# A change to a kernel

A Trainium2 kernel in raw Bass. Each change is traced through the code before it is run; then its result is given, and at the end why.

## The inputs

From the reference program:

~~~python
kernel_name = 'mk_adaln_d1_jaxref_r8_9651f8'
~~~

The reference program's inputs, by name, type and shape:

~~~text
L0_attn_x: float32 [16, 256, 128]
L0_attn_Wq: float32 [128, 128]
L0_attn_bq: float32 [128]
L0_attn_Wk: float32 [128, 128]
L0_attn_bk: float32 [128]
L0_attn_Wv: float32 [128, 128]
L0_attn_bv: float32 [128]
L0_attn_Wo: float32 [128, 128]
L0_attn_bo: float32 [128]
L0_attn_W1: float32 [128, 512]
L0_attn_b1: float32 [512]
L0_attn_W2: float32 [512, 128]
L0_attn_b2: float32 [128]
L0_attn_g1: float32 [128]
L0_attn_beta1: float32 [128]
L0_attn_g2: float32 [128]
L0_attn_beta2: float32 [128]
L0_ffn_W_r: float32 [128, 128]
L0_ffn_W_k: float32 [128, 128]
L0_ffn_W_v: float32 [128, 128]
L0_ffn_mu_r: float32 [128]
L0_ffn_mu_k: float32 [128]
L0_c: float32 [16, 128]
L0_wmod: float32 [128, 768]
~~~

## The kernel

This version passes the check below. Parts that the changes do not touch are left out, as marked.

~~~python
from contextlib import ExitStack
import numpy as np
import concourse.bass as bass
from concourse import mybir
F32 = mybir.dt.float32
BF16 = mybir.dt.bfloat16
ALU = mybir.AluOpType
ACT = mybir.ActivationFunctionType
S, L, D = 16, 256, 128
NC = L // 128
H, DH = 16, 8
FF = 4
# ... lines 13 to 17 left out
G1, BETA1, MU, B1, BQ, B2, G2, BETA2, BO, COLS = (S + i for i in (0, 1, 2, 4, 8, 9, 10, 11, 12, 15))
CA, CB, SAMCA, SB, MOVE, KEEP, FIRST, SHIFT, ROW, KINDS = 0, 1, 2, 3, 4, 6, 8, 10, 11, 12
G_ROW, GB_ROW, GATE_ROW = range(3)
R_W, K_W = range(2)
DIRECT = 2
BV_PARTS = ((2, 8), (8, 16))
GM_PARTS = ((0, 2), (2, 6), (6, 11), (11, 16))
LAST = S - 1
def build(nc, a, out, scratch):
    with ExitStack() as ctx:
# ... lines 28 to 31 left out
        banks = [ctx.enter_context(nc.psum_tensor(f"bank{i}", [128, 512], F32)) for i in range(8)]
        kqvo = sb("kqvo", [128, 4, D])
        wk, wq, wv, wo = (kqvo[:, i, :] for i in range(4))
        w12 = sb("w12", [128, 2, FF * 128])
        w1, w2 = w12[:, 0, :], w12[:, 1, :].rearrange("p (f d) -> p f d", f=FF)
        mix_w = sb("mix_w", [128, 3, D])
        wrT, wkT, wvT = (mix_w[:, i, :] for i in range(3))
        cols = sb("cols", [128, COLS])
# ... lines 40 to 45 left out
        ones3 = sb("ones3", [128, 128], BF16)
        bq_col = sb("bq_col", [128, 1])
        b1_cols = sb("b1_cols", [128, FF])
        beta1_b2 = sb("beta1_b2", [128, 1])
        neg1 = sb("neg1", [128, 1])
# ... lines 51 to 57 left out
        raw_mod = sb("raw_mod", [128, 4 * S])
        warm = sb("warm", [128, 128])
        mod_rows = sb("mod_rows", [S, 3, D])
        bv_rows = sb("bv_rows", [S, D])
# ... lines 62 to 66 left out
        bias_parts = sb("bias_parts", [128, D], BF16)
        x_all = sb("x_all", [128, S * NC, D])
        bv_row = sb("bv_row", [128, S, D])
        gm_rows = sb("gm_rows", [128, S, 3, D])
        n1 = [sb(f"n1_{p}", [128, NC, D]) for p in range(2)]
        hT = [sb(f"hT{p}", [128, L]) for p in range(2)]
        exp_k = sb("exp_k", [128, NC, D])
        k_sb = sb("k_sb", [128, NC, D])
        exp_q = sb("exp_q", [128, L])
        relu_q = sb("relu_q", [128, L])
        qT = sb("qT", [128, L])
        a_sb = sb("a_sb", [128, D])
        wv_mod = [sb(f"wv_mod{p}", [128, D]) for p in range(2)]
        wv_plus = [sb(f"wv_plus{p}", [128, D + H]) for p in range(2)]
        mean_r, shift_n1, one_pair = (sb(n, [128, NC]) for n in ("mean_r", "shift_n1", "one_pair"))
# ... lines 82 to 86 left out
        ny = sb("ny", [128, NC, D])
        x1T = sb("x1T", [128, L])
        hid = sb("hid", [128, FF, L])
# ... lines 90 to 109 left out
        NORMS = ("n1", "ny", "z", "n3", "end")
# ... lines 111 to 113 left out
        rstd = {n: sb(f"rstd_{n}", [128, NC]) for n in NORMS}
        x_in = [sem(f"x_in{i}") for i in range(4)]
        cols_loaded, kq_loaded = sem("cols_loaded"), sem("kq_loaded")
        wmod_loaded = [sem(f"wmod_loaded{i}") for i in range(2)]
        wvo_loaded, w12_loaded, mix_loaded = map(sem, ("wvo_loaded", "w12_loaded", "mix_loaded"))
# ... lines 119 to 123 left out
        const_pool, const_dve = sem("const_pool"), sem("const_dve")
        tanh_c_ok, silu_ok = sem("tanh_c_ok"), sem("silu_ok")
        warm_ok, gates_turned, rows_ok, raw_ok = map(sem, ("warm_ok", "gates_turned", "rows_ok", "raw_ok"))
        cols_mm, bv_mm, bias_mm, b1_mm = map(sem, ("cols_mm", "bv_mm", "bias_mm", "b1_mm"))
        bq_ok, b1_ok = sem("bq_ok"), sem("b1_ok")
        parts, cols_ok, bv_ok = sem("parts"), sem("cols_ok"), sem("bv_ok")
        gate_ok, shift_cols, pad_ok = sem("gate_ok"), sem("shift_cols"), sem("pad_ok")
        direct_mm, direct_ok = sem("direct_mm"), sem("direct_ok")
# ... lines 132 to 134 left out
        (hT_ok, x1T_ok, expk_ok, expq_ok, attT_ok, hida_ok, hidb_ok, keep_ok, a_ok, tanh_ok, reluk_ok, ksq_ok) = map(
            sem, ("hT_ok x1T_ok expk_ok expq_ok attT_ok hida_ok hidb_ok keep_ok a_ok tanh_ok reluk_ok "
                 "ksq_ok").split())
# ... lines 138 to 148 left out
        mean_ok, shift_n1_ok, xb_ok, wvg_ok, out_ok, wvp_ok = map(sem, "mean_ok shift_n1_ok xb_ok wvg_ok out_ok wvp_ok".split())
# ... lines 150 to 153 left out
        def chunked(bank):
            return bank[:, 0:NC * D].rearrange("p (c d) -> p c d", c=NC)
# ... lines 156 to 158 left out
        def live(s):
            return 0 <= s < S
        def draining(t):
            return t >= S
# ... lines 163 to 168 left out
        def hidden_bank(t):
            return banks[3] if draining(t) else banks[6]
        def need(eng, signal, count, most=S):
            count = min(count, most)
            if count > 0:
                eng.wait_ge(signal, count)
        block = ctx.enter_context(nc.Block())
        @block.sync
        def _(sp):
# ... lines 178 to 187 left out
            def load_bv(i):
                first, end = BV_PARTS[i]
                sp.dma_start(bv_row[:, first:end, :],
                             scratch["bv"][first:end, :].unsqueeze(0).broadcast_to([128, end - first, D])).then_inc(bv_in[i], 16)
            def load_gm(i):
                first, end = GM_PARTS[i]
# ... lines 194 to 217 left out
        def _(act):
            act.dma_start(cols[:, :], a["cols"]).then_inc(cols_loaded, 16)
            act.wait_ge(const_dve, 2)
            nc.scalar.activation(table_load[:, :], neg1[:, :], ACT.Tanh)
            act.dma_start(bias3[:, :], a["bk"].rearrange("(a d) -> a d", a=1).broadcast_to([3, D])).then_inc(bias_loaded, 16)
            act.wait_ge(cols_loaded, 16)
            nc.scalar.activation(tanh_c[:, :], cols[:, 0:S], ACT.Tanh, scale=0.5).then_inc(tanh_c_ok, 1)
            act.wait_ge(pad_ok, 1)
            act.dma_start(bv_pad[0:1, :], a["bv"].rearrange("(a d) -> a d", a=1)).then_inc(bv_loaded, 16)
            def take_n1(s):
                need(act, aks_mm, s - 1)
                need(act, shift_n1_ok, s + 1)
                if s < 5:
                    act.wait_ge(x_in[(0, 1, 2, 2, 3)[s]], 16)
                for c in range(NC):
                    last = nc.scalar.activation(n1[s % 2][:, c, :], x_all[:, NC * s + c, :], ACT.Identity,
                                                scale=rstd["n1"][:, c:c + 1], bias=shift_n1[:, c:c + 1])
# ... lines 235 to 243 stand in the diff
                need(act, attT_mm, s + 1)
                nc.scalar.activation(attT[:, :], banks[0][:, 0:L], ACT.Copy).then_inc(attT_ok, 1)
            def keep_first(s):
                nc.scalar.activation(keepT[:, :, 0:1], modT[:, FIRST:FIRST + 2, s:s + 1], ACT.Copy)
# ... lines 248 to 266 stand in the diff
                    if sc == 0:
                        act.wait_ge(shift_cols, 2)
                    keep_first(sc)
# ... lines 270 to 307 stand in the diff
                    need(act, reluk_ok, sc + 1)
                    nc.scalar.activation(ksqT[:, :], relu_k[:, :], ACT.Square).then_inc(ksq_ok, 1)
                    need(act, prod_ok, sc)
                    need(act, r_mm, sc + 1)
# ... lines 312 to 324 stand in the diff
                act.wait_ge(relu_signal, count)
                nc.scalar.activation(square[:, part], relu[:, part], ACT.Square).then_inc(signal, 1)
            s13, s14 = LAST - 2, LAST - 1
            whole, c0, c1 = slice(0, L), slice(0, 128), slice(128, L)
            act.wait_ge(x1T_mm, S)
            nc.scalar.activation(x1T[:, :], banks[7][:, 0:L], ACT.Identity, scale=cols[:, G1:G1 + 1],
                                 bias=beta1_b2[:, :]).then_inc(x1T_ok, 1)
            def hidden_of_last(f):
                act.wait_ge((w1a_mm, w1b_mm)[f // 2], S + f % 2)
                nc.scalar.activation(hid[:, f, :], banks[(7, 3, 0, 4)[f]][:, 0:L], ACT.Relu,
                                     bias=b1_cols[:, f:f + 1]).then_inc(hid_last, 1)
            def h2_of(s, tile, signal):
                act.wait_ge(h2T_mm, s + 1)
                nc.scalar.activation(tile[:, 1:1 + L], banks[2][:, 0:L], ACT.Identity, scale=mod_col(CB, s),
                                     bias=mod_col(SB, s)).then_inc(signal, 1)
# ... lines 340 to 344 left out
            for c in range(NC):
                last = nc.scalar.activation(n3[:, c, :], x2[s14 % 3][:, c, :], ACT.Identity, scale=rstd["n3"][:, c:c + 1],
                                            bias=shift_n3[:, c:c + 1])
# ... lines 348 to 354 left out
            def h2_of_last(c):
                act.wait_ge(h2T_last[c], 1)
                nc.scalar.activation(h2[1][:, 1 + c * 128:1 + (c + 1) * 128], banks[(7, 3)[c]][:, 0:128], ACT.Identity,
                                     scale=mod_col(CB, LAST), bias=mod_col(SB, LAST)).then_inc(h2_ok[1], 1)
# ... lines 359 to 361 left out
            def tanh_of_last(c):
                act.wait_ge(r_last[c], 1)
                nc.scalar.activation(tanh_last[:, c, :], banks[(4, 1)[c]][:, c * D:(c + 1) * D], ACT.Tanh,
                                     scale=0.5).then_inc(tanh_last_ok[c], 1)
# ... lines 366 to 380 left out
        def _(pool):
# ... lines 382 to 397 left out
            pool.wait_ge(const_dve, 5)
            def norm_scale(name, count):
                need(pool, mv_ok[name], count)
                nc.gpsimd.tensor_tensor(vare[name][:, :], mv[name][:, :, 1], eps[:, :], ALU.add).then_inc(vare_ok[name], 1)
# ... lines 402 to 404 left out
                nc.gpsimd.tensor_tensor(rstd[name][:, :], vare[name][:, :], power[:, :], ALU.pow).then_inc(rstd_ok[name], 1)
            def first_scale(s):
                norm_scale("n1", s + 1)
                need(pool, rstd_ok["n1"], s + 1)
                nc.gpsimd.tensor_tensor(mean_r[:, :], mv["n1"][:, :, 0], rstd["n1"][:, :], ALU.mult).then_inc(mean_ok, 1)
                need(pool, mean_ok, s + 1)
                need(pool, n1_ok, s)
                nc.gpsimd.tensor_tensor(shift_n1[:, :], one_pair[:, :], mean_r[:, :], ALU.subtract).then_inc(shift_n1_ok, 1)
            def plus_row(s):
                need(pool, wvm_ok, s - 1)
                need(pool, kv_mm, s - 1)
                if s == DIRECT:
                    pool.wait_ge(const_pool, 9)
# ... lines 418 to 424 stand in the diff
                pool.wait_ge(gate_ok, 1)
# ... lines 426 to 431 stand in the diff
                pool.wait_ge(cols_loaded, 16)
                nc.gpsimd.tensor_tensor(gate_cols[:, G_ROW:GB_ROW + 1, :], gates[:, 0:1, :].broadcast_to([128, 2, S]),
                                        cols[:, G2:G2 + 2].unsqueeze(2).broadcast_to([128, 2, S]), ALU.mult)
                nc.gpsimd.tensor_scalar(gate_cols[:, GATE_ROW, :], gates[:, 1, :], 0.5, None, ALU.mult).then_inc(gate_ok, 1)
            def gate_weights(s):
                need(pool, v_mm, s - 3)
                pool.wait_ge(gm_in[part_of(GM_PARTS, s)], 16)
                nc.gpsimd.tensor_tensor(gate_tile(s)[:, :], wvT, gm_rows[:, s, GATE_ROW, :], ALU.mult).then_inc(wvg_ok, 1)
            def x_plus_shift(s, tile):
                pool.wait_ge(gm_in[part_of(GM_PARTS, s)], 16)
                nc.gpsimd.tensor_tensor(tile[:, :, :], x_all[:, NC * s:NC * (s + 1), :],
                                        gm_rows[:, s, GB_ROW:GB_ROW + 1, :].broadcast_to([128, NC, D]),
                                        ALU.add).then_inc(xb_ok, 1)
            def take_out(s):
                need(pool, stored[s % 2], 16 * (s // 2), 16 * S)
                need(pool, prod_ok, s + 1)
# ... lines 448 to 453 stand in the diff
                    gate_columns()
                if live(t - 4) and t < S:
                    if sc == 0:
                        pool.wait_ge(mix_loaded, 16)
                    gate_weights(sc)
                if t == MIX_AT:
                    pool.wait_ge(mix_loaded, 16)
                    pool.wait_ge(cols_loaded, 16)
                    nc.gpsimd.tensor_tensor(mix_now[:, :, :], mix_w[:, 0:2, :],
                                            cols[:, MU:MU + 2].unsqueeze(2).broadcast_to([128, 2, D]),
                                            ALU.mult).then_inc(mixw_ok, 1)
# ... lines 465 to 469 left out
                y_first = t == S
# ... lines 471 to 500 left out
            first, second = slice(0, 1), slice(1, 2)
# ... lines 502 to 510 left out
        def _(dve):
# ... lines 512 to 521 left out
            def norm_stats(name, source):
                for c in range(NC):
                    ins = nc.vector.bn_stats(stats[name][:, c, :], source(c))
                ins.then_inc(stats_ok[name], 1)
            def norm_mv(name, count=None):
                if count is not None:
                    dve.wait_ge(const_dve, 1)
                    need(dve, stats_ok[name], count)
                for c in range(NC):
                    ins = nc.vector.bn_aggr(mv[name][:, c, :], stats[name][:, c, :])
                ins.then_inc(mv_ok[name], 1)
# ... lines 533 to 538 left out
            def x_chunk(t):
                return lambda c: x_all[:, NC * t + c, :]
# ... lines 541 to 552 left out
            nc.vector.tensor_tensor(bq_col[:, :], cols[:, BQ:BQ + 1], banks[6][:, 0:1], ALU.subtract).then_inc(bq_ok, 1)
            dve.wait_ge(bias_loaded, 16)
            nc.vector.scalar_tensor_tensor(bias_k[:, :], bias3[:, :], 1.0, banks[6][0:3, D:2 * D], ALU.add,
                                           ALU.subtract).then_inc(parts, 1)
            def bias_part(i):
                source = rest if i else bias_k
                dve.wait_ge(parts, 2 + 2 * i)
                nc.vector.tensor_copy(high[i][:, :], source[:, :]).then_inc(parts, 1)
                dve.wait_ge(parts, 3 + 2 * i)
                dest = bias_parts[0:3, :] if i else rest[:, :]
                nc.vector.scalar_tensor_tensor(dest, high[i][:, :], part_mask[:, i:i + 1], source[:, :], ALU.mult,
                                               ALU.add).then_inc(parts, 1)
            bias_part(0)
            dve.wait_ge(cols_mm, 1)
            nc.vector.tensor_scalar(modT[:, CA, :], banks[1][:, 0:S], 1.0, None, ALU.add).then_inc(cols_ok, 1)
            dve.wait_ge(cols_ok, 1)
            nc.vector.scalar_tensor_tensor(modT[:, SHIFT, :], banks[1][:, S:2 * S], cols[:, BO:BO + 1], modT[:, CA, :], ALU.add,
                                           ALU.subtract)
# ... lines 571 to 584 stand in the diff
                dve.wait_ge(cols_ok, 4)
                for i in range(2):
                    mu = cols[:, MU + i:MU + i + 1]
                    nc.vector.tensor_scalar(modT[:, FIRST + i, :], modT[:, SB, :], mu, None, ALU.mult)
# ... lines 589 to 614 left out
            def step_end(t):
                sd, sc = t - 2, t - 4
# ... lines 617 to 630 left out
            def mix_half(i, s):
                need(dve, (keep_ok, keepk_ok)[i], s + 1)
                nc.vector.scalar_tensor_tensor(mixT[:, i, :], banks[2][:, 0:L], modT[:, MOVE + i, s:s + 1],
                                               keepT[:, i, :], ALU.mult, ALU.add).then_inc((mix_ok, mixk_ok)[i], 1)
            def step(t):
                sa, sb_, sd, sp_, sc = t, t - 1, t - 2, t - 3, t - 4
# ... lines 637 to 641 left out
                def q_elu():
                    need(dve, expq_ok, sa + 1)
                    nc.vector.scalar_tensor_tensor(qT[:, :], exp_q[:, :], 1.0, relu_q[:, :], ALU.min,
                                                   ALU.add).then_inc(q_ok, 1)
                def attention():
                    need(dve, rden_ok, sb_ + 1)
                    for c in range(NC):
                        last = nc.vector.tensor_tensor(att[:, c, :].rearrange("p (h d) -> p h d", h=H),
                                                       u[:, c, 0:D].rearrange("p (h d) -> p h d", h=H),
                                                       rden[:, c, :].unsqueeze(2).broadcast_to([128, H, DH]), ALU.mult)
                    last.then_inc(att_ok, 1)
                y_first = t == S
# ... lines 654 to 668 stand in the diff
                    need(dve, den_ok, sb_ + 1)
                    nc.vector.reciprocal(rden[:, :, :], den[:, :, :]).then_inc(rden_ok, 1)
                if t == S:
                    attention()
                if draining(t):
# ... lines 674 to 677 left out
                if live(t - 1) and not draining(t):
                    attention()
                if live(t):
                    need(dve, expk_ok, sa + 1)
# ... lines 682 to 687 stand in the diff
                        y_stats()
                        norm_mv("ny", sb_ + 1)
                    middle(sp_)
                    if y_first:
# ... lines 692 to 700 stand in the diff
                if live(t - 3):
                    norm_mv("n3", sp_ + 1)
                if t < 3:
                    q_elu()
                if t == 0:
                    direct_weights(1)
# ... lines 707 to 713 stand in the diff
                if live(t - 1) and not y_first and t != 1:
                    norm_mv("ny", sb_ + 1)
                if t == S:
                    gated(sc)
                if live(t - 3) and not y_first:
                    take_n3(t)
                if live(t):
                    if t == 0:
                        dve.wait_ge(const_pool, 9)
# ... lines 723 to 728 stand in the diff
                    dve.wait_ge(b1_mm, 1)
                    nc.vector.tensor_tensor(b1_cols[:, :], cols[:, B1:B1 + FF], banks[6][:, 0:FF], ALU.subtract).then_inc(b1_ok, 1)
            steps(step)
# ... lines 732 to 737 left out
            def vare_of(name, part, count):
                dve.wait_ge(mv_ok[name], count)
                nc.vector.tensor_scalar(vare[name][:, part], mv[name][:, part, 1], EPS_LN, None, ALU.add).then_inc(vare_last, 1)
# ... lines 741 to 807 left out
        def _(pe):
            pe.wait_ge(warm_ok, 1)
            def keep_warm(count):
                for _ in range(count):
                    nc.tensor.matmul(banks[7][:, 0:128], warm[:, :], warm[:, :], start=True, stop=True)
            keep_warm(WARM)
            def modulation_columns(bank, chunks, first=0):
                for i, chunk in enumerate(chunks, first):
                    last = nc.tensor.matmul(bank[:, i * S:(i + 1) * S], wmod[:, chunk * D:(chunk + 1) * D], siluT[:, :],
                                            start=True, stop=True)
                return last
            pe.wait_ge(kq_loaded, 16)
            pe.wait_ge(cols_loaded, 16)
            nc.tensor.matmul(banks[6][:, 0:1], wq, cols[:, BO:BO + 1], start=True, stop=True)
            nc.tensor.matmul(banks[6][0:3, D:2 * D], cols[:, BO:BO + 3], wk, start=True, stop=True).then_inc(bias_mm, 1)
            keep_warm(1)
            pe.wait_ge(silu_ok, 2)
# ... lines 825 to 850 stand in the diff
            def direct_row(s):
                pe.wait_ge(cols_ok, 3)
                pe.wait_ge(wvo_loaded, 16)
                pe.wait_ge(bv_loaded, 16)
                dest = banks[2][:, s * D:(s + 1) * D]
                nc.tensor.matmul(dest, modT[:, ROW, s:s + 1].broadcast_to([128, 128]), wv, start=True, stop=False)
                nc.tensor.matmul(dest, part128[:, :], bv_pad[:, :], start=False, stop=True).then_inc(direct_mm, 1)
            def transpose_in(bank, tile, signal):
                for c in range(NC):
                    last = nc.tensor.transpose(bank[:, c * 128:(c + 1) * 128], tile[:, c, :], ident[:, :])
                last.then_inc(signal, 1)
            def residual_into(bank, tileT, c):
                return nc.tensor.matmul(bank[:, c * D:(c + 1) * D], tileT[:, c * 128:(c + 1) * 128], ident[:, :],
                                        start=(c == 0), stop=False, is_transpose=True)
            def feed_forward_out(f0, f1):
                for f in range(f0, f1):
                    for c in range(NC):
                        last = nc.tensor.matmul(banks[6][:, c * D:(c + 1) * D], hid[:, f, c * 128:(c + 1) * 128], w2[:, f, :],
                                                start=False, stop=(f == FF - 1 and c == NC - 1))
                return last
# ... lines 871 to 875 left out
            def attention_transposes(s):
                need(pe, att_ok, s + 1)
                need(pe, hT_ok, s + 2)
                need(pe, reluk_ok, s - 3)
                transpose_in(banks[0], att, attT_mm)
            def output_product(s):
                need(pe, attT_ok, s + 1)
                need(pe, ny_ok, s)
                if s == 0:
                    pe.wait_ge(raw_ok, 1)
                for c in range(NC):
                    residual_into(banks[1], hT[s % 2], c)
                    last = nc.tensor.matmul(banks[1][:, c * D:(c + 1) * D], attT[:, c * 128:(c + 1) * 128], wo,
                                            start=False, stop=(c == NC - 1))
                last.then_inc(y_mm, 1)
            def attention_product(s):
                if live(s):
                    need(pe, kvs_ok, s + 1)
                    need(pe, q_ok, s + 1)
                    if s == LAST:
                        need(pe, ny_ok, s)
                    for c in range(NC):
                        last = nc.tensor.matmul(attention_bank(s)[:, c * (D + H):(c + 1) * (D + H)],
                                                qT[:, c * 128:(c + 1) * 128], kvs[:, :], start=True, stop=True)
                    last.then_inc(u_mm, 1)
            def mix_products(t):
                sc = t - 4
                if live(t - 4):
# ... lines 904 to 907 left out
                    nc.tensor.matmul(banks[0][:, 0:L], wkT, mixT[:, 1, :], start=True, stop=True).then_inc(kk_mm, 1)
                    need(pe, mix_ok, sc + 1)
                    need(pe, k_ok, sc + 5)
                    for c in range(NC):
# ... lines 912 to 940 stand in the diff
                    n3_transposes(t)
# ... lines 942 to 1018 stand in the diff
                    need(pe, q_ok, sc + 5)
                    need(pe, prod_ok, sc)
                    for c in range(NC):
# ... lines 1022 to 1036 stand in the diff
                return slice(c * 128, (c + 1) * 128)
            def hidden_of_last(f):
                return nc.tensor.matmul(banks[(7, 3, 0, 4)[f]][:, 0:L], w1[:, f * 128:(f + 1) * 128], x1T[:, :],
                                        start=True, stop=True)
            pe.wait_ge(x1T_ok, S)
            hidden_of_last(0).then_inc(w1a_mm, 1)
            pe.wait_ge(hidb_ok, LAST)
            hidden_of_last(1).then_inc(w1a_mm, 1)
            pe.wait_ge(reluk_ok, s13)
            hidden_of_last(2).then_inc(w1b_mm, 1)
            pe.wait_ge(tanh_ok, s13)
            hidden_of_last(3).then_inc(w1b_mm, 1)
            pe.wait_ge(z1_ok, LAST)
# ... lines 1050 to 1159 left out
~~~

## The check

Each version is built for the chip and then run in the instruction-level simulator with its race detector on. The run must end, and the outputs must be finite and agree with the reference within bounds. A version can fail by a data race, a semaphore race, a deadlock, NaN or inf, wrong values, a read of memory that it has not written, or a refusal by the build. The simulator fills memory that was never written with NaN and refuses most reads of bytes that still belong to an earlier tile.

## Change 1, to the kernel above

~~~diff
--- before.py
+++ after.py
@@ -235,9 +235,10 @@
                 last.then_inc(n1_ok, 1)
             take_n1(0)
             act.wait_ge(cols_ok, 2)
-            def raw_columns():
-                act.wait_ge(cols_mm, 2)
-                nc.scalar.activation(raw_mod[:, :], banks[1][:, 0:4 * S], ACT.Copy).then_inc(raw_ok, 1)
+            def raw_columns(i):
+                act.wait_ge(cols_mm, 2 + i)
+                part = slice((2 - 2 * i) * S, (4 - 2 * i) * S)
+                nc.scalar.activation(raw_mod[:, part], banks[1][:, part], ACT.Copy).then_inc(raw_ok, 1)
             def mod_col(kind, s):
                 return modT[:, kind, s:s + 1]
             def attention_turned(s):
@@ -248,19 +249,81 @@
             def keep(i, s):
                 nc.scalar.activation(keepT[:, i, 1:L], banks[2][:, 0:L - 1], ACT.Identity, scale=mod_col(KEEP + i, s),
                                      bias=mod_col(SB, s)).then_inc((keep_ok, keepk_ok)[i], 1)
+            def h_turned(s):
+                need(act, y_mm, s - 1)
+                need(act, hT_mm, s + 1)
+                nc.scalar.activation(hT[s % 2][:, :], banks[0][:, 0:L], ACT.Identity, scale=mod_col(CA, s),
+                                     bias=mod_col(SHIFT, s)).then_inc(hT_ok, 1)
+            def x1_turned(s):
+                need(act, x1T_mm, s + 1)
+                nc.scalar.activation(x1T[:, :], banks[7][:, 0:L], ACT.Identity, scale=cols[:, G1:G1 + 1],
+                                     bias=beta1_b2[:, :]).then_inc(x1T_ok, 1)
+            def k_exponent(s):
+                need(act, k_mm, s + 1)
+                nc.scalar.activation(exp_k[:, :, :], chunked(banks[4]), ACT.Exp, bias=neg1[:, :]).then_inc(expk_ok, 1)
+            def q_exponent(s):
+                need(act, q_ok, s)
+                need(act, q_mm, s + 1)
+                nc.scalar.activation(exp_q[:, :], banks[5][:, 0:L], ACT.Exp, bias=bq_col[:, :])
+            def q_relu():
+                nc.scalar.activation(relu_q[:, :], banks[5][:, 0:L], ACT.Relu, bias=bq_col[:, :]).then_inc(expq_ok, 1)
+            def hidden_out(s, f):
+                if f % 2 == 0:
+                    need(act, (w1a_mm, w1b_mm)[f // 2], s + 1)
+                bank = hidden_bank(s + 2) if f >= 2 else banks[7]
+                last = nc.scalar.activation(hid[:, f, :], bank[:, f % 2 * L:(f % 2 + 1) * L], ACT.Relu, bias=b1_cols[:, f:f + 1])
+                if f % 2:
+                    last.then_inc((hida_ok, hidb_ok)[f // 2], 1)
+            def state_out(s):
+                need(act, aks_mm, s + 1)
+                nc.scalar.activation(a_sb[:, :], banks[3][:, 0:D], ACT.Copy).then_inc(a_ok, 1)
+            def weights_of(s):
+                act.wait_ge(wvo_loaded, 16)
+                need(act, wvp_ok, s - 1 - DIRECT)
+                nc.scalar.activation(wv_mod[s % 2][:, :], wv, ACT.Copy, scale=mod_col(CA, s)).then_inc(wvm_ok, 1)
+            def first_steps():
+                h_turned(0)
+                k_exponent(0)
+                act.wait_ge(bq_ok, 1)
+                q_exponent(0)
+                q_relu()
+                state_out(0)
+                h_turned(1)
+                raw_columns(0)
+                act.wait_ge(bv_mm, 1)
+                nc.scalar.activation(bv_rows[:, :], banks[6][0:S, 2 * D:3 * D], ACT.Copy).then_inc(bv_ok, 1)
+                k_exponent(1)
+                q_exponent(1)
+                raw_columns(1)
+                q_relu()
+                attention_turned(0)
+                state_out(1)
+                take_n1(2)
+                weights_of(2)
+                act.wait_ge(gates_turned, 1)
+                nc.scalar.activation(mod_rows[:, :, :], banks[2][0:S, D:4 * D].rearrange("p (k d) -> p k d", k=3),
+                                     ACT.Copy).then_inc(rows_ok, 1)
+                h_turned(2)
+                k_exponent(2)
+                q_exponent(2)
+                x1_turned(0)
+                q_relu()
+                attention_turned(1)
+                state_out(2)
+                act.wait_ge(b1_ok, 1)
+                for f in range(FF):
+                    hidden_out(0, f)
+                take_n1(3)
+                weights_of(3)
             def step(t):
                 sa, sb_, sd, sc = t, t - 1, t - 2, t - 4
+                if t < 3:
+                    if t == 0:
+                        first_steps()
+                    return
                 if live(t):
-                    need(act, y_mm, sa - 1)
-                    need(act, hT_mm, sa + 1)
-                    nc.scalar.activation(hT[t % 2][:, :], banks[0][:, 0:L], ACT.Identity, scale=mod_col(CA, sa),
-                                         bias=mod_col(SHIFT, sa)).then_inc(hT_ok, 1)
-                if t == 1:
-                    raw_columns()
-                if live(t - 2):
-                    need(act, x1T_mm, sd + 1)
-                    nc.scalar.activation(x1T[:, :], banks[7][:, 0:L], ACT.Identity, scale=cols[:, G1:G1 + 1],
-                                         bias=beta1_b2[:, :]).then_inc(x1T_ok, 1)
+                    h_turned(sa)
+                x1_turned(sd)
                 if live(t - 4):
                     need(act, mix_ok, sc)
                     need(act, h2T_mm, sc + 1)
@@ -270,38 +333,17 @@
                     keep(R_W, sc)
                     keep(K_W, sc)
                 if live(t):
-                    need(act, k_mm, sa + 1)
-                    nc.scalar.activation(exp_k[:, :, :], chunked(banks[4]), ACT.Exp, bias=neg1[:, :]).then_inc(expk_ok, 1)
-                    if t == 0:
-                        act.wait_ge(bq_ok, 1)
-                    if t == 1:
-                        attention_turned(0)
-                    need(act, q_ok, sa)
-                    need(act, q_mm, sa + 1)
-                    nc.scalar.activation(exp_q[:, :], banks[5][:, 0:L], ACT.Exp, bias=bq_col[:, :])
-                    nc.scalar.activation(relu_q[:, :], banks[5][:, 0:L], ACT.Relu, bias=bq_col[:, :]).then_inc(expq_ok, 1)
-                if live(t - 2):
-                    if sd == 0:
-                        act.wait_ge(b1_ok, 1)
-                    need(act, w1a_mm, sd + 1)
-                    nc.scalar.activation(hid[:, 0, :], banks[7][:, 0:L], ACT.Relu, bias=b1_cols[:, 0:1])
-                if live(t - 1) and t != 1:
-                    attention_turned(sb_)
-                if live(t - 2):
-                    nc.scalar.activation(hid[:, 1, :], banks[7][:, L:2 * L], ACT.Relu, bias=b1_cols[:, 1:2]).then_inc(hida_ok, 1)
-                if live(t - 2):
-                    need(act, w1b_mm, sd + 1)
-                    for f in range(2, FF):
-                        last = nc.scalar.activation(hid[:, f, :], hidden_bank(t)[:, (f - 2) * L:(f - 1) * L], ACT.Relu,
-                                                    bias=b1_cols[:, f:f + 1])
-                    last.then_inc(hidb_ok, 1)
+                    k_exponent(sa)
+                    q_exponent(sa)
+                    q_relu()
+                hidden_out(sd, 0)
+                attention_turned(sb_)
+                for f in range(1, FF):
+                    hidden_out(sd, f)
                 if live(t):
-                    need(act, aks_mm, sa + 1)
-                    nc.scalar.activation(a_sb[:, :], banks[3][:, 0:D], ACT.Copy).then_inc(a_ok, 1)
-                if DIRECT <= t + 1 < S:
-                    act.wait_ge(wvo_loaded, 16)
-                    need(act, wvp_ok, sa - DIRECT)
-                    nc.scalar.activation(wv_mod[(t + 1) % 2][:, :], wv, ACT.Copy, scale=mod_col(CA, sa + 1)).then_inc(wvm_ok, 1)
+                    state_out(sa)
+                if live(t + 1):
+                    weights_of(t + 1)
                 if live(t - 4):
                     need(act, kk_mm, sc + 1)
                     nc.scalar.activation(relu_k[:, :], banks[0][:, 0:L], ACT.Relu).then_inc(reluk_ok, 1)
@@ -312,13 +354,6 @@
                     nc.scalar.activation(tanh_r[:, :, :], chunked(banks[4]), ACT.Tanh, scale=0.5).then_inc(tanh_ok, 1)
                 if live(t + 1):
                     take_n1(t + 1)
-                if t == 1:
-                    act.wait_ge(gates_turned, 1)
-                    nc.scalar.activation(mod_rows[:, :, :], banks[2][0:S, D:4 * D].rearrange("p (k d) -> p k d", k=3),
-                                         ACT.Copy).then_inc(rows_ok, 1)
-                if t == 0:
-                    act.wait_ge(bv_mm, 1)
-                    nc.scalar.activation(bv_rows[:, :], banks[6][0:S, 2 * D:3 * D], ACT.Copy).then_inc(bv_ok, 1)
             steps(step)
             def squared_relu(bank, relu, square, part, relu_signal, signal, count):
                 nc.scalar.activation(relu[:, part], bank[:, part], ACT.Relu).then_inc(relu_signal, 1)
@@ -418,7 +453,7 @@
                 pool.wait_ge(bv_in[part_of(BV_PARTS, s)], 16)
                 nc.gpsimd.tensor_tensor(wv_plus[s % 2][:, 0:D], wv_mod[s % 2][:, :], bv_row[:, s, :], ALU.add).then_inc(wvp_ok, 1)
             first_scale(0)
-            def gate_columns():
+            def gate_parts():
                 raw = raw_mod[:, 2 * S:4 * S].rearrange("p (k s) -> p k s", k=2)
                 pool.wait_ge(raw_ok, 1)
                 nc.gpsimd.tensor_scalar(gate_sign[:, :, :], raw, 0.0, 0.5, ALU.is_ge, ALU.subtract).then_inc(gate_ok, 1)
@@ -426,6 +461,7 @@
                 nc.gpsimd.tensor_tensor(gate_size[:, :, :], gate_sign[:, :, :], raw, ALU.mult).then_inc(gate_ok, 1)
                 pool.wait_ge(gate_ok, 2)
                 nc.gpsimd.tensor_scalar(gate_pos[:, :, :], gate_size[:, :, :], 0.125, 4.0, ALU.max, ALU.mult).then_inc(gate_ok, 1)
+            def gate_columns():
                 pool.wait_ge(gate_ok, 3)
                 nc.gpsimd.tensor_tensor(gates[:, :, :], gate_sign[:, :, :], gate_pos[:, :, :], ALU.mult).then_inc(gate_ok, 1)
                 pool.wait_ge(gate_ok, 4)
@@ -448,6 +484,8 @@
                 nc.gpsimd.tensor_tensor(out_sb[s % 2][:, :, :], x2[s % 3][:, :, :], prod[:, :, :], ALU.add).then_inc(out_ok, 1)
             def step(t):
                 sa, sb_, sd, sp_, sc = t, t - 1, t - 2, t - 3, t - 4
+                if t == 1:
+                    gate_parts()
                 if live(t + 1):
                     first_scale(sa + 1)
                 if t == 1:
@@ -571,14 +609,23 @@
             nc.vector.tensor_tensor(modT[:, SAMCA, :], banks[1][:, S:2 * S], modT[:, CA, :], ALU.subtract).then_inc(cols_ok, 1)
             dve.wait_ge(cols_ok, 2)
             nc.vector.tensor_scalar(modT[:, ROW, :], modT[:, SAMCA, :], 1.0 / 128, None, ALU.mult).then_inc(cols_ok, 1)
+            dve.wait_ge(x_in[1], 16)
+            norm_stats("n1", x_chunk(1))
+            dve.wait_ge(mean_ok, 1)
+            norm_mv("n1", 2)
             bias_part(1)
+            def second_n1(c):
+                if c == 0:
+                    dve.wait_ge(shift_n1_ok, 2)
+                return nc.vector.tensor_scalar(n1[1][:, c, :], x_all[:, NC + c, :], rstd["n1"][:, c:c + 1],
+                                               shift_n1[:, c:c + 1], ALU.mult, ALU.add)
             def direct_weights(s):
                 dve.wait_ge(direct_mm, DIRECT)
                 dve.wait_ge(wvo_loaded, 16)
                 nc.vector.scalar_tensor_tensor(wv_plus[s][:, 0:D], wv, modT[:, CA, s:s + 1], banks[2][:, s * D:(s + 1) * D],
                                                ALU.mult, ALU.add).then_inc(direct_ok, 1)
             def second_columns():
-                dve.wait_ge(raw_ok, 1)
+                dve.wait_ge(raw_ok, 2)
                 nc.vector.tensor_scalar(modT[:, CB, :], raw_mod[:, 0:S], 1.0, None, ALU.add)
                 nc.vector.tensor_copy(modT[:, SB, :], raw_mod[:, S:2 * S]).then_inc(cols_ok, 1)
             def shift_columns():
@@ -654,15 +701,20 @@
                 def y_stats():
                     need(dve, y_mm, sb_ + 1)
                     norm_stats("ny", lambda c: y[:, c, :])
-                if live(t + 1):
-                    if t in (0, 1, 3):
+                if t == 0:
+                    second_n1(0)
+                if live(t + 1) and t:
+                    if t in (1, 3):
                         dve.wait_ge(x_in[(1, 2, 2, 3)[t]], 16)
                     norm_stats("n1", x_chunk(t + 1))
                     need(dve, stats_ok["n1"], sa + 2)
+                    if t == 1:
+                        need(dve, mean_ok, sa + 1)
+                        norm_mv("n1")
                 if live(t - 1):
                     need(dve, u_mm, sb_ + 1)
                     nc.vector.tensor_scalar(den[:, :, :], u[:, :, D:D + H], EPS_ATTN, None, ALU.add).then_inc(den_ok, 1)
-                if live(t + 1):
+                if live(t + 1) and t > 1:
                     need(dve, mean_ok, sa + 1)
                     norm_mv("n1")
                 if live(t - 1):
@@ -682,6 +734,7 @@
                     nc.vector.scalar_tensor_tensor(k_sb[:, :, :], exp_k[:, :, :], 1.0, chunked(banks[4]), ALU.min,
                                                    ALU.max).then_inc(k_ok, 1)
                 if t == 0:
+                    second_n1(1).then_inc(n1_ok, 1)
                     direct_weights(0)
                 if live(t - 3):
                     if y_first:
@@ -692,9 +745,6 @@
                         normalise("ny", ny, lambda c: y[:, c, :], sb_ + 1, ny_ok)
                     need(dve, x2_ok, sp_ + 1)
                     norm_stats("n3", lambda c: x2_p[:, c, :])
-                if t == 1:
-                    y_stats()
-                    norm_mv("ny", 1)
                 if live(t - 4) and not draining(t):
                     mix_half(K_W, sc)
                     mix_half(R_W, sc)
@@ -707,7 +757,7 @@
                 if t == 2:
                     second_columns()
                     shift_columns()
-                if live(t - 1) and not y_first and t != 1:
+                if live(t - 1) and not y_first:
                     y_stats()
                 if live(t) and not (t < 3):
                     q_elu()
@@ -723,6 +773,8 @@
                     need(dve, kv_mm, sa + 1)
                     need(dve, u_mm, sa)
                     nc.vector.tensor_tensor(kvs[:, :], banks[3][:, 0:D + H], mask[:, :], ALU.mult).then_inc(kvs_ok, 1)
+                if t == 1:
+                    norm_mv("ny", 1)
                 if live(t - 1) and not y_first:
                     normalise("ny", ny, lambda c: y[:, c, :], sb_ + 1, ny_ok)
                 if t == 1:
@@ -825,26 +877,22 @@
             pe.wait_ge(wmod_loaded[0], 16)
             modulation_columns(banks[1], (1, 0)).then_inc(cols_mm, 1)
             keep_warm(WARM_N1)
-            def second_modulation(part):
+            def second_modulation(chunks, first):
                 pe.wait_ge(wmod_loaded[1], 16)
                 pe.wait_ge(cols_ok, 3)
-                if part == 0:
-                    modulation_columns(banks[1], (4, 3))
-                else:
-                    modulation_columns(banks[1], (2, 5), 2).then_inc(cols_mm, 1)
+                modulation_columns(banks[1], chunks, first).then_inc(cols_mm, 1)
             def turn_gates():
                 pe.wait_ge(gate_ok, 5)
                 pe.wait_ge(direct_ok, DIRECT)
                 for i in range(3):
                     last = nc.tensor.transpose(banks[2][0:S, (1 + i) * D:(2 + i) * D], gate_cols[:, i, :], ident[:, :])
                 last.then_inc(gates_turned, 1)
-            def hidden_bias():
-                pe.wait_ge(w12_loaded, 16)
-                pe.wait_ge(bv_ok, 1)
-                for f in range(FF):
+            def hidden_bias(f0, f1):
+                for f in range(f0, f1):
                     last = nc.tensor.matmul(banks[6][:, f:f + 1], w1[:, f * 128:(f + 1) * 128], cols[:, B2:B2 + 1],
                                             start=True, stop=True)
-                last.then_inc(b1_mm, 1)
+                if f1 == FF:
+                    last.then_inc(b1_mm, 1)
             def bv_product():
                 nc.tensor.matmul(banks[6][0:S, 2 * D:3 * D], modT[:, ROW, :], wv, start=True, stop=False)
                 nc.tensor.matmul(banks[6][0:S, 2 * D:3 * D], part128[:, 0:S], bv_pad[:, :], start=False, stop=True).then_inc(bv_mm, 1)
@@ -912,29 +960,104 @@
                         last = nc.tensor.matmul(banks[4][:, c * D:(c + 1) * D], mixT[:, 0, c * 128:(c + 1) * 128], wrT,
                                                 start=True, stop=True)
                     last.then_inc(r_mm, 1)
+            def k_product(s):
+                need(pe, hT_ok, s + 1)
+                need(pe, k_ok, s)
+                need(pe, tanh_ok, s - 4)
+                nc.tensor.matmul(chunked(banks[4]), ones3[:, :], bias_parts[:, :].unsqueeze(1).broadcast_to([128, NC, D]),
+                                 start=True, stop=False)
+                for c in range(NC):
+                    last = nc.tensor.matmul(banks[4][:, c * D:(c + 1) * D], hT[s % 2][:, c * 128:(c + 1) * 128],
+                                            wk, start=False, stop=(c == NC - 1))
+                last.then_inc(k_mm, 1)
+            def q_product(s):
+                need(pe, q_ok, s)
+                need(pe, prod_ok, s - 4)
+                nc.tensor.matmul(banks[5][:, 0:L], wq, hT[s % 2][:, :], start=True, stop=True).then_inc(q_mm, 1)
+            def state_product(s):
+                need(pe, k_ok, s + 1)
+                need(pe, kvs_ok, s)
+                need(pe, att_ok, s)
+                for c in range(NC):
+                    last = nc.tensor.matmul(banks[3][:, 0:D], n1[s % 2][:, c, :], k_sb[:, c, :], start=(c == 0),
+                                            stop=(c == NC - 1))
+                last.then_inc(aks_mm, 1)
+            def value_of_state(s):
+                need(pe, a_ok, s + 1)
+                if s < DIRECT:
+                    pe.wait_ge(direct_ok, s + 1)
+                else:
+                    need(pe, wvp_ok, s - 1)
+                nc.tensor.matmul(banks[3][:, 0:D + H], a_sb[:, :], wv_plus[s % 2][:, :], start=True, stop=True).then_inc(kv_mm, 1)
+            def n1_transposes(s):
+                need(pe, n1_ok, s + 1)
+                need(pe, attT_ok, s - 1)
+                need(pe, reluk_ok, s - 4)
+                transpose_in(banks[0], n1[s % 2], hT_mm)
+            def ny_transposes(s):
+                need(pe, ny_ok, s + 1)
+                need(pe, hida_ok, s)
+                transpose_in(banks[7], ny, x1T_mm)
+            def hidden_product(s, f):
+                bank = hidden_bank(s + 2) if f >= 2 else banks[7]
+                return nc.tensor.matmul(bank[:, f % 2 * L:(f % 2 + 1) * L], w1[:, f * 128:(f + 1) * 128], x1T[:, :],
+                                        start=True, stop=True)
+            def first_steps():
+                pe.wait_ge(const_pool, 4)
+                n1_transposes(0)
+                direct_row(0)
+                direct_row(1)
+                pe.wait_ge(parts, 6)
+                pe.wait_ge(const_dve, 7)
+                k_product(0)
+                q_product(0)
+                bv_product()
+                state_product(0)
+                n1_transposes(1)
+                second_modulation((2, 5), 2)
+                value_of_state(0)
+                k_product(1)
+                attention_product(0)
+                q_product(1)
+                second_modulation((4, 3), 0)
+                pe.wait_ge(w12_loaded, 16)
+                pe.wait_ge(bv_ok, 1)
+                hidden_bias(0, 2)
+                attention_transposes(0)
+                state_product(1)
+                output_product(0)
+                value_of_state(1)
+                turn_gates()
+                n1_transposes(2)
+                attention_product(1)
+                hidden_bias(2, FF)
+                k_product(2)
+                q_product(2)
+                attention_transposes(1)
+                ny_transposes(0)
+                state_product(2)
+                need(pe, x1T_ok, 1)
+                hidden_product(0, 0)
+                hidden_product(0, 1).then_inc(w1a_mm, 1)
+                pe.wait_ge(b1_ok, 1)
+                hidden_product(0, 2)
+                hidden_product(0, 3).then_inc(w1b_mm, 1)
+                output_product(1)
+                value_of_state(2)
+                need(pe, hidb_ok, 1)
+                for c in range(NC):
+                    residual_into(banks[6], x1T, c)
+                feed_forward_out(0, FF).then_inc(z_mm, 1)
             def step(t):
                 sa, sb_, sd, sc = t, t - 1, t - 2, t - 4
-                def hidden_product(f):
-                    bank = hidden_bank(t) if f >= 2 else banks[7]
-                    return nc.tensor.matmul(bank[:, f % 2 * L:(f % 2 + 1) * L], w1[:, f * 128:(f + 1) * 128], x1T[:, :],
-                                            start=True, stop=True)
+                if t < 3:
+                    if t == 0:
+                        first_steps()
+                    return
                 if live(t):
-                    need(pe, n1_ok, sa + 1)
-                    need(pe, attT_ok, sa - 1)
-                    need(pe, reluk_ok, sa - 4)
-                    if t == 0:
-                        pe.wait_ge(const_pool, 4)
-                    transpose_in(banks[0], n1[t % 2], hT_mm)
+                    n1_transposes(sa)
                     attention_product(sb_)
-                    if t == 0:
-                        direct_row(0)
-                        direct_row(1)
-                        pe.wait_ge(parts, 6)
-                        pe.wait_ge(const_dve, 7)
-                if live(t - 2):
-                    need(pe, ny_ok, sd + 1)
-                    need(pe, hida_ok, sd)
-                    transpose_in(banks[7], ny, x1T_mm)
+                ny_transposes(sd)
                 if live(t - 4):
                     if sc == 0:
                         pe.wait_ge(rows_ok, 1)
@@ -942,77 +1065,33 @@
                 if draining(t):
                     attention_product(sb_)
                 if live(t):
-                    need(pe, hT_ok, sa + 1)
-                    need(pe, k_ok, sa)
-                    need(pe, tanh_ok, sa - 4)
-                    nc.tensor.matmul(chunked(banks[4]), ones3[:, :], bias_parts[:, :].unsqueeze(1).broadcast_to([128, NC, D]),
-                                     start=True, stop=False)
-                    for c in range(NC):
-                        last = nc.tensor.matmul(banks[4][:, c * D:(c + 1) * D], hT[t % 2][:, c * 128:(c + 1) * 128],
-                                                wk, start=False, stop=(c == NC - 1))
-                    last.then_inc(k_mm, 1)
-                    if t == 1:
-                        attention_transposes(0)
-                    need(pe, q_ok, sa)
-                    need(pe, prod_ok, sa - 4)
-                    nc.tensor.matmul(banks[5][:, 0:L], wq, hT[t % 2][:, :], start=True, stop=True).then_inc(q_mm, 1)
-                    if t == 0:
-                        bv_product()
-                    if t == 1:
-                        output_product(0)
-                if live(t - 2):
-                    need(pe, x1T_ok, sd + 1)
-                    hidden_product(0)
-                    hidden_product(1).then_inc(w1a_mm, 1)
-                    if sd == 0:
-                        pe.wait_ge(b1_ok, 1)
-                    if draining(t):
-                        need(pe, kvs_ok, S)
-                        need(pe, hidb_ok, sd)
-                    else:
-                        need(pe, z1_ok, sd)
-                    hidden_product(2)
-                if live(t - 1) and t != 1:
-                    attention_transposes(sb_)
-                if live(t - 2):
-                    hidden_product(3).then_inc(w1b_mm, 1)
+                    k_product(sa)
+                    q_product(sa)
+                need(pe, x1T_ok, sd + 1)
+                hidden_product(sd, 0)
+                hidden_product(sd, 1).then_inc(w1a_mm, 1)
+                if draining(t):
+                    need(pe, kvs_ok, S)
+                    need(pe, hidb_ok, sd)
+                else:
+                    need(pe, z1_ok, sd)
+                hidden_product(sd, 2)
+                attention_transposes(sb_)
+                hidden_product(sd, 3).then_inc(w1b_mm, 1)
                 if live(t):
-                    need(pe, k_ok, sa + 1)
-                    need(pe, kvs_ok, sa)
-                    need(pe, att_ok, sa)
-                    for c in range(NC):
-                        last = nc.tensor.matmul(banks[3][:, 0:D], n1[t % 2][:, c, :], k_sb[:, c, :], start=(c == 0),
-                                                stop=(c == NC - 1))
-                    last.then_inc(aks_mm, 1)
-                    if t == 0:
-                        second_modulation(0)
-                    if t == 1:
-                        hidden_bias()
-                if live(t - 1) and t != 1:
-                    output_product(sb_)
+                    state_product(sa)
+                output_product(sb_)
                 mix_products(t)
-                if live(t - 2):
-                    if draining(t):
-                        need(pe, z1_ok, sd)
-                        need(pe, hida_ok, sd + 1)
-                    else:
-                        need(pe, hidb_ok, sd + 1)
-                    for c in range(NC):
-                        residual_into(banks[6], x1T, c)
+                if draining(t):
+                    need(pe, z1_ok, sd)
+                    need(pe, hida_ok, sd + 1)
+                else:
+                    need(pe, hidb_ok, sd + 1)
+                for c in range(NC):
+                    residual_into(banks[6], x1T, c)
                 if live(t):
-                    need(pe, a_ok, sa + 1)
-                    if t < DIRECT:
-                        pe.wait_ge(direct_ok, t + 1)
-                    else:
-                        need(pe, wvp_ok, sa - 1)
-                    nc.tensor.matmul(banks[3][:, 0:D + H], a_sb[:, :], wv_plus[t % 2][:, :], start=True, stop=True).then_inc(kv_mm, 1)
-                if t == 0:
-                    second_modulation(1)
-                    keep_warm(1)
-                if t == 1:
-                    turn_gates()
-                if live(t - 2):
-                    feed_forward_out(0, 2)
+                    value_of_state(sa)
+                feed_forward_out(0, 2)
                 if live(t - 4):
                     need(pe, ksq_ok, sc + 1)
                     need(pe, wvg_ok, sc + 1)
@@ -1022,15 +1101,14 @@
                         last = nc.tensor.matmul(banks[5][:, c * D:(c + 1) * D], ksqT[:, c * 128:(c + 1) * 128], gate_tile(sc)[:, :],
                                                 start=True, stop=True)
                     last.then_inc(v_mm, 1)
-                if live(t - 2):
-                    if draining(t):
-                        need(pe, hidb_ok, sd + 1)
-                        feed_forward_out(2, 3)
-                        pe.wait_ge(ny_ok, S)
-                        transpose_in(banks[7], ny, x1T_mm)
-                        feed_forward_out(3, FF).then_inc(z_mm, 1)
-                    else:
-                        feed_forward_out(2, FF).then_inc(z_mm, 1)
+                if draining(t):
+                    need(pe, hidb_ok, sd + 1)
+                    feed_forward_out(2, 3)
+                    pe.wait_ge(ny_ok, S)
+                    transpose_in(banks[7], ny, x1T_mm)
+                    feed_forward_out(3, FF).then_inc(z_mm, 1)
+                else:
+                    feed_forward_out(2, FF).then_inc(z_mm, 1)
             steps(step)
             s13, s14 = LAST - 2, LAST - 1
             def tokens(c):
~~~

### Trace

1. The diff, in order.
- ACT: `raw_columns(i)` splits the copy of bank 1 columns 0:64 into `raw_mod` (cols_mm 2 and 3, two raw_ok increments). Helpers are added, `first_steps()` replaces t = 0..2, and the n1 of sample 1 leaves ACT.
- Pool: `gate_parts` is split from `gate_columns` and moved ahead of `first_scale(2)`.
- DVE preamble: stats and mv for n1 of sample 1, plus `second_n1`, which writes n1[1]. `second_columns` waits raw_ok 2.
- DVE step: n1 stats start at t = 1, mv is earlier at t = 1, the ny statistics move, and `norm_mv("ny", 1)` follows kvs.
- PE: `second_modulation(chunks, first)` increments cols_mm on each call. `hidden_bias` is split (bank 6).
- PE: helpers and `first_steps()` replace t = 0..2; the steady step is rewritten (banks 0 to 7).

2. Semaphore counts of the modulation halves. cols_mm is 1 after chunks (1, 0). PE runs `second_modulation((2, 5), 2)`, writing bank 1 columns 32:64, cols_mm = 2. It later runs `second_modulation((4, 3), 0)`, writing columns 0:32, cols_mm = 3. ACT with i = 0 waits for 2 and copies `slice(2*S, 4*S)` = 32:64; with i = 1 it waits for 3 and copies 0:32. The contents match. Pool waits raw_ok 1 and reads 32:64; DVE waits raw_ok 2 and reads 0:32. Both readers get the right half.

3. Does `output_product(0)` overwrite bank 1 too early, since it still waits only `raw_ok, 1`? It also waits attT_ok 1. ACT's `attention_turned(0)` comes after `raw_columns(1)` in its queue, which is strict FIFO, and the same dependence on a later ACT increment serves exp_q and relu_q. attT_ok 1 therefore follows the second copy. Closed by `need(pe, attT_ok, s + 1)`.

4. n1 of sample 1. DVE preamble: `dve.wait_ge(x_in[1], 16)`, stats_ok reaches 2, `dve.wait_ge(mean_ok, 1)` protects mv read by Pool, then mv_ok = 2. Pool's `first_scale(1)` waits n1_ok 1, then gives shift_n1_ok 2. `second_n1(0)` waits for that, and `second_n1(1)` raises n1_ok to 2. Can two engines meet one n1_ok wait? ACT raises to 1; DVE's increment depends on shift_n1_ok 2, which depends on n1_ok 1. ACT's third depends on shift_n1_ok 3, hence on n1_ok 2. The order is a chain. ACT rewrites n1[1] in `take_n1(3)` after aks_mm 2. Closed.

5. rstd["n1"] of sample 2 must not replace what `second_n1` reads. Pool needs mv_ok 3, raised by DVE at t = 1, behind both `second_n1` instructions on the same queue. Closed. At t = 1, stats_ok 3 and mean_ok 2 precede `norm_mv("n1")`.

6. Deadlock check, first trips.
- PE: n1_transposes(0), k_product(0), q_product(0), state_product(0) (k_ok 1), n1_transposes(1) (n1_ok 2, raised by DVE right after k_sb(0)).
- `value_of_state(0)` waits a_ok 1 and direct_ok 1; both come without any later PE instruction. kvs(0) on DVE waits kv_mm 1, then PE's attention_product(0) can go.
- ACT waits cols_mm 2, bv_mm 1, k_mm 2, q_mm 2, then cols_mm 3; PE issues these in an order that meets them.
- DVE at t = 1 needs u_mm 1, expk_ok 2, expq_ok 2, y_mm 1, kv_mm 2. PE's attention_transposes(0), state_product(1), output_product(0), value_of_state(1) follow with their inputs available.
- turn_gates waits gate_ok 5; Pool's chain starts from raw_ok 1 and needs mv_ok 3, early in DVE t = 1.
- DVE ends t = 1 on b1_mm, after PE's attention_product(1), whose kvs_ok 2 and q_ok 2 are already raised. No cycle shows.

7. t = 2. hT[0] is rewritten after y_mm 1. ny_transposes(0) has ny_ok 1, x1T_ok 1 releases the hidden products, and `pe.wait_ge(b1_ok, 1)` guards bank 6. State_out(2) has aks_mm 3. hidb_ok 1 guards the residual into bank 6. Closed. In the steady step, `weights_of(t + 1)` needs wvp_ok s − 3 = t − 2, the old value.

8. Bank 6 at the split: `hidden_bias(0, 2)` writes columns 0:2 while ACT copies columns 256:384 to bv_rows. `pe.wait_ge(bv_ok, 1)` orders them, though no byte is shared. DVE likewise reads direct rows of bank 2 only after direct_mm reaches DIRECT, both rows. The bank is the unit the code protects.

9. The same question for bank 1: is `raw_columns(0)`, an ACT read of bank 1 columns 32:64 over all partitions, ordered with PE's `second_modulation((4, 3), 0)`, a write of columns 0:32 of that bank? The Trainium skill's PSUM page states that two engines in one bank and quadrant at once collide even at disjoint columns, so ordering must be by bank.

10. Waits of PE between the two modulation calls: a_ok 1, direct_ok 1, hT_ok 2, k_ok 1, kvs_ok 1, q_ok 1, then wmod_loaded and cols_ok 3. ACT's queue is state_out(0) (a_ok 1), h_turned(1) (hT_ok 2), raw_columns(0), bv_rows. Both ACT signals are raised before raw_columns(0). direct_ok, k_ok, kvs_ok and q_ok come from DVE at t = 0, whose visible waits are shift_n1_ok 2, expk_ok 1, direct_mm, expq_ok 1, const_pool 9 and kv_mm 1. None follows raw_ok. Pool's first raw_ok wait is at t = 1, after `first_scale(1)`. The increments of const_pool are left out, but they would have to follow `gate_parts` to help.

11. So nothing shown makes the write of columns 0:32 wait for the read of 32:64. Before the change both halves were written before the only cols_mm 2 increment, so ACT's read followed every modulation write and the pair did not exist. In time, k_product(1), attention_product(0) and q_product(1) lie between, so an actual overlap is unlikely; the order is by duration only.

12. Forecast. Values, counts and progress close in steps 2 to 8. The one fault met is the unordered bank 1 pair of ACT read and PE write, early in the kernel. A detector that works from semaphore order by bank reports it as a data race; one that needs real overlap would let it pass.

Verdict before the run: it fails with a data race (chance of passing: 30 in 100).

### Result

The version failed with a data race.

~~~text
PsumBankConflict: PSUM bank conflict (core 0): PE WRITE(bank1) and the earlier Activation READ(bank1) both use PSUM bank 1, partitions 0-31, and nothing orders them: the earlier instruction is Activation instruction #14 and engine PE is only synchronized with Activation instructions through #13.
Prior Instruction I-138 : ACT Activation wait:S[cols_mm]>=2 out=[dt.float32@raw_mod_set+32:[[64, 128], [1, 32]]] in=[dt.float32@bank1_set+32:[[512, 128], [1, 32]], 0, 1, 0] func=ActivationFunctionType.Copy  update:S[raw_ok]++1
Current Instruction I-2535 :  PE Matmult wait:S[cols_ok]>=3 out=[dt.float32@bank1_set:[[512, 128], [1, 16]]] in=[dt.float32@siluT_set:[[16, 128], [1, 16]], dt.float32@wmod_set+512:[[768, 128], [1, 128]]] start_tensor_calc=True stop_tensor_calc=True tile_size=(128, 128) tile_position=(0, 0) 
~~~

## Trying a fix

Steps 9 to 11 found this fault: Activation instruction #14, I-138, is `raw_columns(0)` reading `bank1`; I-2535 is PE's first write from `second_modulation((4, 3), 0)`. PE is synchronized only through Activation #13. A wait for `raw_ok` 1 just before that call supplies the order and keeps the split.

~~~diff
--- before.py
+++ after.py
@@ -1020,4 +1020,5 @@
                 attention_product(0)
                 q_product(1)
+                pe.wait_ge(raw_ok, 1)
                 second_modulation((4, 3), 0)
                 pe.wait_ge(w12_loaded, 16)
~~~

The first `raw_ok` increment follows the read of columns 32:64, so both later modulation products come after it. ACT needs only `cols_mm` 2 and earlier PE results to raise it, so no cycle forms; the second increment follows `cols_mm` 3 and hence this wait. Bank 1's next writer is behind `attT_ok` 1. The remaining risk is a second fault in the reordered first steps, especially one that rests on left-out lines. Chance of passing: 80 in 100.

The patched version passed the check.

The run confirms that the added wait orders the reported bank 1 pair and that no other fault or deadlock then shows; the patched version was not run on a chip. The patch cures the fault and keeps both split copies. What it rules out is that the products of chunks 4 and 3 run alongside the first copy, which is the fault itself. The printed code shows no other place that needs the same wait.

## Why change 1 failed

The deciding rule comes from the message and the Trainium skill's PSUM page: two engines on one PSUM bank and quadrant must be ordered, even at disjoint columns.

The earlier kernel had one copy waiting `cols_mm, 2`, raised after all four chunks, so no modulation write could follow the read.

A chip is exposed as well: the page gives a collision error with mostly wrong read data if the accesses overlap. `value_of_state(0)` and three products stand between the two modulation calls, but they do not order the pair. The failing version was not run on a chip.

The trace in hindsight. Steps 9 to 11 decided it, with the right pair and cause. The counts there hold: a_ok 1 and hT_ok 2 are PE's only waits on ACT in that stretch.

Step 10's list of DVE waits leaves out `dve.wait_ge(wvo_loaded, 16)`, a load semaphore that orders nothing against the copy. The same step rests on left-out DVE and const_pool lines; the message settles that none of them orders the pair.

Step 12 left open whether the checker goes by semaphore order or by real overlap. The words "nothing orders them" settle that it goes by order. The pass of the patched version settles that the progress traced in step 6 holds with one more wait. It also bears out step 3: `output_product(0)` still waits for `raw_ok, 1`, and attT_ok 1 puts it after the second copy.

To carry over. When one copy out of a PSUM bank is split so that its first half starts before the producer's last writes, check that each later write by another engine to that bank, in a 32-partition quadrant that the copy reads, is ordered after the first copy, by its own wait or by an earlier one, even when the columns are disjoint.
